# A change to a kernel

A Trainium2 kernel in raw Bass. Each change is traced through the code before it is run; then its result is given, and at the end why.

## The inputs

From the reference program:

~~~python
kernel_name = 'mk_conv_attn_hybrid_d2_conv_nhwc256_r4_ff904c'
~~~

The reference program's inputs, by name, type and shape:

~~~text
x: float32 [2, 16, 16, 64]
L0_conv_in_proj_w: float32 [64, 256]
L0_conv_conv_w: float32 [128, 128, 3, 3]
L0_conv_conv_b: float32 [128]
L0_conv_xproj_w: float32 [192, 128]
L0_conv_dt_w: float32 [4, 128, 16]
L0_conv_dt_b: float32 [4, 128]
L0_conv_A_logs: float32 [4, 128, 16]
L0_conv_Ds: float32 [4, 128]
L0_conv_out_proj_w: float32 [128, 64]
L1_attn_Wq: float32 [64, 64]
L1_attn_bq: float32 [64]
L1_attn_Wk: float32 [64, 64]
L1_attn_bk: float32 [64]
L1_attn_Wv: float32 [64, 64]
L1_attn_bv: float32 [64]
L1_ffn_router_w: float32 [8, 64]
L1_ffn_w1: float32 [8, 682, 64]
L1_ffn_w2: float32 [8, 64, 682]
L1_ffn_w3: float32 [8, 682, 64]
~~~

## The kernel

This version passes the check below. Parts that the changes do not touch are left out, as marked.

~~~python
import concourse.bass as bass
from concourse import mybir
from contextlib import ExitStack
FP32 = mybir.dt.float32
BF16 = mybir.dt.bfloat16
FP32R = mybir.dt.float32r
ALU = mybir.AluOpType
ACT = mybir.ActivationFunctionType
AX = mybir.AxisListType
B, H, W, C = 2, 16, 16, 64
L = H * W
T = B * L
P = 128
NT = T // P
D = 2 * C
N = 16
R = 16
K = 4
G = 32
E = 8
HID = 682
# ... lines 22 to 27 stand in the diff
NEG = -1.0e30
def hybrid_kernel(nc, x_grp, x_chan, x_tok, in_proj, conv_w, conv_b, xproj, dt_wb, a_logs, d_skip,
                  out_proj, w_qkv, w_router, w_up, w_down, out):
    ctx = ExitStack()
    with ctx:
        def sb(name, shape, dt=FP32):
            return ctx.enter_context(nc.sbuf_tensor(name, shape, dt))
        def sem(name):
            return ctx.enter_context(nc.semaphore(name))
        ps = ctx.enter_context(nc.psum_tensor("ps", [P, 8, 512], FP32))
        xg = sb("xg", [B * G, 2 * L])
        xc = sb("xc", [C, T])
        xt = sb("xt", [P, NT, C])
        w_in = sb("w_in", [C, 2 * D])
# ... lines 42 to 49 stand in the diff
        dsk = sb("dsk", [D, K])
        w_out = sb("w_out", [D, C])
        wqkv = sb("wqkv", [C + 1, 3, C])
        w_rt = sb("w_rt", [C, E])
        wraw = sb("wraw", [2 * C, 2, 2, 2, HID])
        wup = sb("wup", [2 * C, 2, 2, 2, HID], FP32R)
        wdn = sb("wdn", [P, 2, 2, HT, C])
        ident = sb("ident", [P, P])
        flip = sb("flip", [D, D])
        sel_row = sb("sel_row", [3 * 2 * N, 2 * N], BF16)
        sel_grp = sb("sel_grp", [B * G, B, G, 2])
        band = sb("band", [P, 2, L])
        rank = sb("rank", [P, E])
        st_g = sb("st_g", [B * G, 6])
        mr_g = sb("mr_g", [B * G, 2])
        sd_g = sb("sd_g", [B * G, 1])
        mr_c = sb("mr_c", [C, B, 2])
        xn = sb("xn", [C, T])
        xpad = sb("xpad", [D, B, H + 2, W + 2])
# ... lines 69 to 84 stand in the diff
        wnext = rings[:].rearrange("p r n -> p (r n)")[:, 0:2 * 4 * HID].bitcast(FP32R).rearrange(
            "p (s a b h) -> p s a b h", s=2, a=2, b=2)
        yg = sb("yg", [D, T])
        t1 = sb("t1", [P, NT, C])
        t2 = sb("t2", [P, NT, C])
# ... lines 90 to 97 left out
        tnT = sb("tnT", [C + 1, T])
        qT = sb("qT", [C, T])
        kT = sb("kT", [C, T])
# ... lines 101 to 109 left out
        fT = sb("fT", [C, T])
        fh = sb("fh", [P, T], FP32R)
        fl = sb("fl", [P, T], FP32R)
# ... lines 113 to 125 left out
        si = sb("si", [P, 2, T])
        gl = sb("gl", [P, 4, T])
        ysb = sb("ysb", [P, T])
# ... lines 129 to 131 left out
        warm = sb("warm", [1, 1])
        x_in, xt_in, win_in, conv_in, prm_in, qkv_in, out_in = (
            sem(n) for n in ("x_in", "xt_in", "win_in", "conv_in", "prm_in", "qkv_in", "out_in"))
        raw_in = [sem(f"raw_in{i}") for i in range(2)]
        down_in = [sem(f"down_in{i}") for i in range(2)]
        slot_ready = [sem(f"slot_ready{i}") for i in range(2)]
        w_rounded, w_split, fT_kept = (sem(n) for n in ("w_rounded", "w_split", "fT_kept"))
        stored = sem("stored")
# ... lines 140 to 158 stand in the diff
        y_ready, yg_ready, op_ready = (sem(n) for n in ("y_ready", "yg_ready", "op_ready"))
        ve_ready, sdt_ready, tn_ready, tnT_ready, tnT_kept = (
            sem(n) for n in ("ve_ready", "sdt_ready", "tn_ready", "tnT_ready", "tnT_kept"))
        qk_ready, v_ready, q_kept, k_kept, v_kept, s_ready, mx_ready, pr_ready = (
            sem(n) for n in ("qk_ready", "v_ready", "q_kept", "k_kept", "v_kept", "s_ready",
                             "mx_ready", "pr_ready"))
        prT_ready, prT_kept_a, prT_kept_d, o_ready = (
            sem(n) for n in ("prT_ready", "prT_kept_a", "prT_kept_d", "o_ready"))
        fT_ready, lo_ready, lsub_ready, le_ready = (
            sem(n) for n in ("fT_ready", "lo_ready", "lsub_ready", "le_ready"))
        up_ready, silu_ready, glu_ready, down_done, y_kept, yT_ready, y_added, res_ready = (
            sem(n) for n in ("up_ready", "silu_ready", "glu_ready", "down_done", "y_kept", "yT_ready",
                             "y_added", "res_ready"))
        block = ctx.enter_context(nc.Block())
        def wait(eng, s, value):
            if isinstance(value, int) and value <= 0:
                return
# ... lines 176 to 188 stand in the diff
            sp.dma_start(xg[:], x_grp).then_inc(x_in, 16)
            sp.dma_start(xc[:], x_chan).then_inc(x_in, 16)
            sp.dma_start(w_in[:], in_proj).then_inc(win_in, 16)
            sp.dma_start(w_conv[:], conv_w).then_inc(conv_in, 16)
# ... lines 193 to 196 left out
            def load_raw(pair):
                for half in range(2):
                    sp.dma_start(wraw[half * C:(half + 1) * C, pair % 2],
                                 w_up[:, 2 * pair:2 * pair + 2]).then_inc(raw_in[pair % 2], 16)
# ... lines 201 to 213 left out
            for pair in range(2, PAIRS):
                sp.wait_ge(w_split, pair - 1)
                sp.wait_ge(up_ready, STEPS * (pair - 1))
                sp.dma_start(wup[:, pair % 2].rearrange("p a b h -> p (a b h)").bitcast(FP32),
# ... lines 218 to 224 left out
        def _(pool):
            done = [0]
            def step(ins):
                done[0] += 1
                ins.then_inc(pool_step, 1)
            def wait_steps():
                pool.wait_ge(pool_step, done[0])
            step(nc.gpsimd.memset(sel_grp[:], 0.0))
# ... lines 233 to 238 stand in the diff
            step(nc.gpsimd.affine_select(out=ident[:], in_=ident[:], compare_op=ALU.not_equal, fill=1.0,
                                         base=0, pattern=[[-1, P]], channel_multiplier=1))
            step(nc.gpsimd.affine_select(out=flip[:], in_=flip[:], compare_op=ALU.not_equal, fill=1.0,
                                         base=1 - D, pattern=[[1, D]], channel_multiplier=1))
            for part in range(3):
# ... lines 244 to 254 stand in the diff
            step(nc.gpsimd.iota(rank[:], pattern=[[-1, E]], base=E, channel_multiplier=0,
                                allow_small_or_imprecise_dtypes=True))
            for sign in (1, -1):
                wait_steps()
# ... lines 259 to 279 stand in the diff
                nc.gpsimd.tensor_tensor(to[C:2 * C, pair % 2], wraw[C:2 * C, pair % 2],
                                        to[C:2 * C, pair % 2].bitcast(FP32), ALU.subtract
                                        ).then_inc(slot_ready[pair] if pair < 2 else w_split, 1)
                if pair < 2:
                    pool.wait_ge(slot_ready[pair], 1)
                else:
                    pool.wait_ge(w_split, pair - 1)
        @block.scalar
        def _(act):
            act.dma_start(b_conv[:], conv_b).then_inc(prm_in, 16)
# ... lines 290 to 300 stand in the diff
                last = nc.scalar.activation(xpad[:, b, 1:H + 1, 1:W + 1],
                                            ps[:, 0, b * L:(b + 1) * L].rearrange("p (h w) -> p h w", h=H), ACT.Copy)
# ... lines 303 to 340 stand in the diff
                    col = BODY * i + q
                    nc.scalar.activation(da[:, q, :, 1:L],
                                         delta[:, k % 2, :].rearrange("p (b l) -> p b l", b=B)[:, :, 1:L], ACT.Exp,
                                         scale=a_neg[:, bass.ds(k * N + col, 1)]).then_inc(da_ready, 1)
                    if q % 2:
# ... lines 346 to 363 stand in the diff
            nc.scalar.activation(v[:], ps[:, 4, 0:NT * C].rearrange("p (t c) -> p t c", t=NT), ACT.Copy).then_inc(v_kept, 1)
            act.wait_ge(mx_ready, 1)
# ... lines 366 to 380 stand in the diff
                        S = 2 * STEPS * it + STEPS * half + s
                        rows = HW if s // 2 < HT - 1 else HID - (HT - 1) * HW
                        act.wait_ge(up_ready, S + 1)
                        act.wait_ge(glu_ready, S + 2)
                        nc.scalar.activation(si[0:rows, s % 2, :], ps[0:rows, BANK_H + 2 * (s % 3), :],
                                             ACT.Silu).then_inc(silu_ready, 1)
                        if half == 1 and s == 3:
                            act.wait_ge(down_done, 2 + HT * (2 * it + 1))
                            nc.scalar.activation(ysb[:], ps[:, BANK_O, :], ACT.Copy).then_inc(y_kept, 1)
                act.wait_ge(down_done, 2 + HT * (2 * it + 2))
                act.wait_ge(yT_ready, 2 * it + 1)
                nc.scalar.activation(ysb[:], ps[:, BANK_O + 1, :], ACT.Copy).then_inc(y_kept, 1)
        @block.vector
        def _(dve):
            done = [0]
            def chain(ins):
# ... lines 397 to 409 stand in the diff
            dve.wait_ge(mrc_ready, 1)
            nc.vector.tensor_copy(mr_c[:], ps[0:C, 7, 0:2 * B].rearrange("p (b s) -> p b s", b=B)).then_inc(mrc_copied, 1)
            dve.wait_ge(mrc_copied, 1)
            for b in range(B):
# ... lines 414 to 474 stand in the diff
            dve.wait_ge(op_ready, 1)
            dve.wait_ge(xt_in, 16)
            def over(ap, n):
                return ap.unsqueeze(2).broadcast_to([P, NT, n])
            def layer_norm(src, turn):
                for t in range(NT):
                    chain(nc.vector.bn_stats(st[:, t, :], src[:, t, :]))
                for t in range(NT):
                    chain(nc.vector.bn_aggr(mv[:, t, :], st[:, t, :]))
                chain(nc.vector.tensor_scalar(ve[:], mv[:, :, 1], 1e-5, None, ALU.add))
                nc.vector.tensor_tensor(dm[:], src[:], over(mv[:, :, 0], C), ALU.subtract).then_inc(ve_ready, 1)
                dve.wait_ge(ve_ready, turn)
                dve.wait_ge(sdt_ready, turn)
                chain(nc.vector.reciprocal(rs[:], sd[:]))
                if turn == 1:
                    normed = nc.vector.tensor_tensor(tn[:], dm[:], over(rs[:], C), ALU.mult)
                else:
                    normed = nc.vector.tensor_tensor(tn2[:], dm[:].unsqueeze(2).broadcast_to([P, NT, 2, C]),
                                                     rs[:].unsqueeze(2).unsqueeze(3).broadcast_to([P, NT, 2, C]), ALU.mult)
                normed.then_inc(tn_ready, 1)
            chain(nc.vector.tensor_tensor(t1[:], xt[:], ps[:, 0, 0:NT * C].rearrange("p (t c) -> p t c", t=NT), ALU.add))
# ... lines 496 to 501 left out
            for b in range(B):
                dve.wait_ge(s_ready, b + 1)
                chain(nc.vector.tensor_tensor(sc[:, 2 * b:2 * b + 2, :],
                                              ps[:, 5 + b, :].rearrange("p (t l) -> p t l", t=2), band[:], ALU.add))
            chain(nc.vector.tensor_reduce(mx[:], sc[:], AX.X, ALU.max))
            nc.vector.tensor_scalar(nm[:], mx[:], -(C ** -0.5), None, ALU.mult).then_inc(mx_ready, 1)
# ... lines 508 to 510 left out
            chain(nc.vector.reciprocal(rsum[:], sums[:]))
            dve.wait_ge(o_ready, 1)
            chain(nc.vector.tensor_tensor(ov[:], ps[:, 7, 0:NT * C].rearrange("p (t c) -> p t c", t=NT), over(rsum[:], C), ALU.mult))
            chain(nc.vector.tensor_tensor(t2[:], t1[:], ov[:], ALU.add))
# ... lines 515 to 520 left out
            nc.vector.tensor_tensor(fl[:], ps[:, 2, :], fh[:].bitcast(FP32), ALU.subtract).then_inc(glu_ready, 1)
            dve.wait_ge(lo_ready, 2)
            lps = ps[:, 7, 0:NT * E].rearrange("p (t e) -> p t e", t=NT)
            chain(nc.vector.tensor_reduce(g1[:], lps, AX.X, ALU.max))
            nc.vector.tensor_tensor(lo[:], lps, over(g1[:], E), ALU.subtract).then_inc(lsub_ready, 1)
            dve.wait_ge(le_ready, 1)
            chain(nc.vector.tensor_reduce(g2[:], le[:], AX.X, ALU.add))
            chain(nc.vector.reciprocal(g3[:], g2[:]))
            chain(nc.vector.tensor_tensor(pb[:], le[:], over(g3[:], E), ALU.mult))
            ranks = rank[:].unsqueeze(1).broadcast_to([P, NT, E])
            def pick_largest(src, top, one_hot):
                chain(nc.vector.tensor_reduce(top[:], src[:], AX.X, ALU.max))
                chain(nc.vector.tensor_tensor(key[:], src[:], over(top[:], E), ALU.is_equal))
                chain(nc.vector.tensor_tensor(key[:], key[:], ranks, ALU.mult))
                chain(nc.vector.tensor_reduce(g1[:], key[:], AX.X, ALU.max))
                chain(nc.vector.tensor_tensor(one_hot[:], key[:], over(g1[:], E), ALU.is_equal))
            pick_largest(pb, m1, oh1)
            chain(nc.vector.scalar_tensor_tensor(pb2[:], oh1[:], -4.0, pb[:], ALU.mult, ALU.add))
            pick_largest(pb2, m2, oh2)
            chain(nc.vector.tensor_tensor(g2[:], m1[:], m2[:], ALU.add))
            chain(nc.vector.tensor_scalar(g2[:], g2[:], 1e-9, None, ALU.add))
            chain(nc.vector.reciprocal(g3[:], g2[:]))
            chain(nc.vector.tensor_tensor(oh1[:], oh1[:], oh2[:], ALU.add))
            chain(nc.vector.tensor_tensor(pb[:], pb[:], over(g3[:], E), ALU.mult))
            chain(nc.vector.tensor_tensor(gate[:], oh1[:], pb[:], ALU.mult))
            with nc.vector.Fori(0, PAIRS // 2) as it:
                def add_pair(half):
                    pair = 2 * it + half
                    dve.wait_ge(yT_ready, pair + 1)
                    g_ap = gate[:, :, bass.ds(2 * pair, 2)].unsqueeze(3).broadcast_to([P, NT, 2, C])
                    nc.vector.tensor_tensor(gy[:], ps[:, BANK_O + half, :].rearrange("p (t e c) -> p t e c", t=NT, e=2),
                                            g_ap, ALU.mult).then_inc(y_added, 1)
                    dve.wait_ge(y_added, 2 * pair + 2)
                    nc.vector.tensor_tensor(acc[:], acc[:], gy[:], ALU.add).then_inc(y_added, 1)
                    dve.wait_ge(y_added, 2 * pair + 3)
                for half in range(2):
                    for s in range(STEPS):
# ... lines 558 to 561 left out
                        nc.vector.tensor_tensor(gl[0:rows, s % 4, :], ps[0:rows, BANK_H + 2 * (s % 3) + 1, :],
                                                si[0:rows, s % 2, :], ALU.mult).then_inc(glu_ready, 1)
                        if half == 1 and s == 5:
                            add_pair(0)
                add_pair(1)
            nc.vector.tensor_tensor(res[:], acc[:, :, 0, :], acc[:, :, 1, :], ALU.add).then_inc(res_ready, 1)
# ... lines 568 to 574 stand in the diff
            last.then_inc(mrc_ready, 1)
            pe.wait_ge(xn_ready, B)
            pe.wait_ge(win_in, 16)
            for half in range(2):
                nc.tensor.matmul(ps[:, half, :], w_in[:, half * D:(half + 1) * D], xn[:], start=True,
                                 stop=True).then_inc(xi_ready, 1)
            pe.wait_ge(xi_padded, B)
            pe.wait_ge(conv_in, 16)
            for tap in range(TAPS):
                last = nc.tensor.matmul(ps[:, 2, :], w_conv[:, tap, :],
# ... lines 585 to 649 stand in the diff
                last = nc.tensor.matmul(ps[:, 0, t * C:(t + 1) * C], yg[:, t * P:(t + 1) * P], w_out[:], start=True, stop=True)
            last.then_inc(op_ready, 1)
            pe.wait_ge(tn_ready, 1)
            for t in range(NT):
                last = nc.tensor.matmul(ps[0:C, 1, t * P:(t + 1) * P], tn[:, t, :], ident[:], start=True, stop=True)
            last.then_inc(tnT_ready, 1)
# ... lines 656 to 659 left out
            for t in range(NT):
                last = nc.tensor.matmul(ps[:, 4, t * C:(t + 1) * C], tnT[:, t * P:(t + 1) * P], wqkv[:, 2, :], start=True, stop=True)
            last.then_inc(v_ready, 1)
            pe.wait_ge(q_kept, 1)
            pe.wait_ge(k_kept, 1)
            for b in range(B):
                for t in (2 * b, 2 * b + 1):
                    last = nc.tensor.matmul(ps[:, 5 + b, (t % 2) * L:(t % 2 + 1) * L], qT[:, t * P:(t + 1) * P],
                                            kT[:, b * L:(b + 1) * L], start=True, stop=True)
                last.then_inc(s_ready, 1)
            for t in range(NT):
                pe.wait_ge(pr_ready, t + 1)
                for kt in range(2):
                    at = ((t % 2) * 2 + kt) * P
                    last = nc.tensor.matmul(ps[:, t // 2, at:at + P], pr[:, t, kt * P:(kt + 1) * P], ident[:], start=True, stop=True)
                if t % 2:
                    last.then_inc(prT_ready, 1)
# ... lines 677 to 679 left out
            for t in range(NT):
                for kt in range(2):
                    last = nc.tensor.matmul(ps[:, 7, t * C:(t + 1) * C], prT[:, t, kt, :], v[:, 2 * (t // 2) + kt, :],
                                            start=(kt == 0), stop=(kt == 1))
            last.then_inc(o_ready, 1)
            pe.wait_ge(tn_ready, 2)
            for t in range(NT):
                last = nc.tensor.matmul(ps[:, 2, t * P:(t + 1) * P],
                                        tn2[:, t].rearrange("p a c -> p (a c)"), ident[:], start=True, stop=True)
            last.then_inc(fT_ready, 1)
# ... lines 690 to 693 left out
            with nc.tensor.Fori(0, PAIRS // 2) as it:
                def ups(half, s):
# ... lines 696 to 699 left out
                    for which in range(2):
                        for part, rest in ((fh, False), (fl, True)):
                            last = nc.tensor.matmul(ps[0:rows, BANK_H + 2 * (s % 3) + which, :],
                                                    wup[:, half, e, which, j * HW:j * HW + rows], part[:],
                                                    start=not rest, stop=rest)
                    last.then_inc(up_ready, 1)
                def downs(half, j):
# ... lines 707 to 710 left out
                    for e in range(2):
                        last = nc.tensor.matmul(ps[e * C:(e + 1) * C, BANK_O + half, :], wdn[0:rows, half, e, j, :],
                                                gl[0:rows, (2 * j + e) % 4, :], start=(j == 0), stop=(j == HT - 1))
                    last.then_inc(down_done, 1)
                def turn_pair(half):
                    pe.wait_ge(y_kept, 2 * it + half + 1)
                    for t in range(NT):
                        last = nc.tensor.matmul(ps[:, BANK_O + half, t * P:(t + 1) * P], ysb[:, t * P:(t + 1) * P],
                                                ident[:], start=True, stop=True)
                    last.then_inc(yT_ready, 1)
# ... lines 721 to 769 left out
~~~

## The check

Each version is built for the chip and then run in the instruction-level simulator with its race detector on. The run must end, and the outputs must be finite and agree with the reference within bounds. A version can fail by a data race, a semaphore race, a deadlock, NaN or inf, wrong values, a read of memory that it has not written, or a refusal by the build. The simulator fills memory that was never written with NaN and refuses most reads of bytes that still belong to an earlier tile.

## Change 1, to the kernel above

~~~diff
--- before.py
+++ after.py
@@ -22,6 +22,7 @@
 HT = -(-HID // P)
 HW = -(-HID // HT)
 BODY = 4
+LAG = 3
 PAIRS = E // 2
 STEPS = 2 * HT
 TAPS = 9
@@ -42,8 +43,8 @@
         w_conv = sb("w_conv", [D, TAPS, D])
         b_conv = sb("b_conv", [D, 1])
         w_xp = sb("w_xp", [D, K // 2, 2 * R + 4 * N])
-        w_rep = sb("w_rep", [D, K, 3 * 2 * N + R])
-        w_dt = sb("w_dt", [P, K, D])
+        w_rep = sb("w_rep", [D, K, 3 * 2 * N])
+        w_dt = sb("w_dt", [2 * R + 1, K, D])
         a_log = sb("a_log", [D, K * N])
         a_exp = sb("a_exp", [D, K * N])
         a_neg = sb("a_neg", [D, K * N])
@@ -69,16 +70,15 @@
         zs = sb("zs", [D, T])
         u = sb("u", [D, K, T])
         d_diag = sb("d_diag", [D, K, D])
-        pf = sb("pf", [P, K, T])
-        bc = sb("bc", [3 * 2 * N, K, T], BF16)
-        r1 = sb("r1", [3 * 2 * N, T])
-        ab = sb("ab", [D, T])
-        ex = sb("ex", [D, T])
-        lg = sb("lg", [D, T])
+        dtr = sb("dtr", [2 * R + 1, K // 2, T])
+        bc = sb("bc", [3 * 2 * N, 2, T], BF16)
+        minus = sb("minus", [3 * 2 * N, 2 * 3 * 2 * N], BF16)
+        ex = sb("ex", [D, 2, T])
+        lg = sb("lg", [D, 2, T])
         cr = sb("cr", [D, T])
-        sm = sb("sm", [D, T])
         delta = sb("delta", [D, 2, T])
         du = sb("du", [D, 2, T])
+        bdu = sb("bdu", [D, 2, T])
         rings = sb("rings", [D, 4, BODY * T])
         da = rings[:, 0].rearrange("p (q b l) -> p q b l", q=BODY, b=B)
         hs, cs, hc = (rings[:, r].rearrange("p (q t) -> p q t", q=BODY) for r in (1, 2, 3))
@@ -140,19 +140,19 @@
         pool_step = sem("pool_step")
         dve_step = sem("dve_step")
         warm_set = sem("warm_set")
-        act_step = sem("act_step")
         pad_zero = sem("pad_zero")
-        ones_set = sem("ones_set")
+        dtr_set = sem("dtr_set")
         da_zero = sem("da_zero")
         sd_ready, mr_ready, mrc_ready, mrc_copied, xn_ready = (
             sem(n) for n in ("sd_ready", "mr_ready", "mrc_ready", "mrc_copied", "xn_ready"))
         flip_ready = sem("flip_ready")
-        xi_ready, xi_padded, conv_ready, u_ready, z_done, proj_ready, proj_kept, hi_ready = (
-            sem(n) for n in ("xi_ready", "xi_padded", "conv_ready", "u_ready", "z_done", "proj_ready",
-                             "proj_kept", "hi_ready"))
+        xi_ready, xi_padded, conv_ready, u_ready, z_done = (
+            sem(n) for n in ("xi_ready", "xi_padded", "conv_ready", "u_ready", "z_done"))
+        dtr_ready, dtr_kept, proj_ready, rest_ready, part_kept = (
+            sem(n) for n in ("dtr_ready", "dtr_kept", "proj_ready", "rest_ready", "part_kept"))
         aexp_ready, aneg_ready, diag_ready = (sem(n) for n in ("aexp_ready", "aneg_ready", "diag_ready"))
-        dt_ready, log_ready, bc_ready, delta_ready, du_ready = (
-            sem(n) for n in ("dt_ready", "log_ready", "bc_ready", "delta_ready", "du_ready"))
+        dt_ready, abs_ready, ex_ready, log_ready, delta_ready, du_ready = (
+            sem(n) for n in ("dt_ready", "abs_ready", "ex_ready", "log_ready", "delta_ready", "du_ready"))
         b_ready, b_used, c_ready, c_kept, da_ready, scanned, weighted, summed = (
             sem(n) for n in ("b_ready", "b_used", "c_ready", "c_kept", "da_ready", "scanned",
                              "weighted", "summed"))
@@ -176,13 +176,13 @@
             eng.wait_ge(s, value)
         def states_loop(eng, body):
             for k in range(K):
-                if k == 0:
-                    body(0, 0)
-                yield k
-                with eng.Fori(1 if k == 0 else 0, N // BODY) as i:
+                body(k, 0)
+                with eng.Fori(1, N // BODY - 1) as i:
                     body(k, i)
-        BANK_B, BANK_X, BANK_C, BANK_Y, BANK_DT = 0, 2, 4, 6, 7
-        PROJ_BANKS = (0, 1, 3, 5)
+                body(k, N // BODY - 1)
+        BANK_B, BANK_XP, BANK_C, BANK_Y, BANKS_DT = 0, 2, 4, 6, (7, 3)
+        BANKS_DTR = (5, 1)
+        PRM_IN = 16 * 8
         BANK_H, BANK_O = 0, 6
         @block.sync
         def _(sp):
@@ -233,6 +233,7 @@
             step(nc.gpsimd.memset(ident[:], 0.0))
             step(nc.gpsimd.memset(sel_row[:], 0.0))
             step(nc.gpsimd.memset(flip[:], 0.0))
+            step(nc.gpsimd.memset(minus[:], 0.0))
             wait_steps()
             step(nc.gpsimd.affine_select(out=sel_grp[:], in_=sel_grp[:], compare_op=ALU.not_equal, fill=1.0,
                                          base=0, pattern=[[-G, B], [-1, G], [0, 2]], channel_multiplier=1))
@@ -244,11 +245,17 @@
                 wait_steps()
                 step(nc.gpsimd.affine_select(out=sel_row[:], in_=sel_row[:], compare_op=ALU.not_equal, fill=1.0,
                                              base=-2 * N * part, pattern=[[-1, 2 * N]], channel_multiplier=1))
-            pool.wait_ge(prm_in, 16 * 6)
+            wait_steps()
+            step(nc.gpsimd.affine_select(out=minus[:], in_=minus[:], compare_op=ALU.not_equal, fill=-1.0,
+                                         base=0, pattern=[[0, 2], [-1, 6 * N]], channel_multiplier=1))
+            wait_steps()
+            step(nc.gpsimd.affine_select(out=minus[:], in_=minus[:], compare_op=ALU.is_ge, fill=0.0,
+                                         base=-2 * N, pattern=[[-2 * N, 2], [0, 6 * N]], channel_multiplier=1))
+            pool.wait_ge(prm_in, PRM_IN)
             for k in range(K):
                 half, odd = k // 2, k % 2
-                for col, row in [(0, 2 * R + N * odd), (N, 2 * R + 2 * N + N * odd), (6 * N, R * odd)]:
-                    for copy in range(3 if col < 6 * N else 1):
+                for col, row in [(0, 2 * R + N * odd), (N, 2 * R + 2 * N + N * odd)]:
+                    for copy in range(3):
                         at = col + 2 * N * copy
                         step(nc.gpsimd.tensor_copy(w_rep[:, k, at:at + N], w_xp[:, half, row:row + N]))
             step(nc.gpsimd.memset(band[:], 0.0))
@@ -259,21 +266,20 @@
                 step(nc.gpsimd.affine_select(out=band[:], in_=band[:], compare_op=ALU.is_ge, fill=NEG, base=3,
                                              pattern=[[-sign * P, 2], [sign, L]], channel_multiplier=-sign))
             def body(k, i):
-                for half in range(2):
-                    n = k * N + BODY * i + 2 * half
-                    two = slice(2 * half, 2 * half + 2)
-                    wait(pool, scanned, n + 2)
-                    wait(pool, c_kept, k * N // 2 + BODY // 2 * i + half + 1)
-                    wait(pool, summed, k * N // 2 + BODY // 2 * i + half - 1)
-                    nc.gpsimd.tensor_tensor(hc[:, two], hs[:, two], cs[:, two], ALU.mult).then_inc(weighted, 1)
-            for _ in states_loop(nc.gpsimd, body):
-                pass
-            pool.wait_ge(weighted, K * N // 2)
+                for q in range(BODY):
+                    n = k * N + BODY * i + q
+                    wait(pool, scanned, n + 1)
+                    if q % 2 == 0:
+                        wait(pool, c_kept, k * N // 2 + BODY // 2 * i + q // 2 + 1)
+                    wait(pool, summed, n - BODY + 1)
+                    nc.gpsimd.tensor_tensor(hc[:, q], hs[:, q], cs[:, q], ALU.mult).then_inc(weighted, 1)
+            states_loop(nc.gpsimd, body)
+            pool.wait_ge(weighted, K * N)
             for pair in range(PAIRS):
                 to = wup if pair < 2 else wnext
                 pool.wait_ge(raw_in[pair % 2], 32 * (pair // 2 + 1))
                 if pair == 2:
-                    pool.wait_ge(summed, K * N // 2)
+                    pool.wait_ge(y_ready, 1)
                 if pair >= 2:
                     nc.gpsimd.tensor_copy(to[:, pair % 2], wraw[:, pair % 2]).then_inc(w_rounded, 1)
                 pool.wait_ge(w_rounded, pair + 1)
@@ -290,11 +296,16 @@
             act.dma_start(w_xp[:], xproj).then_inc(prm_in, 16)
             act.dma_start(a_log[:], a_logs).then_inc(prm_in, 16)
             act.dma_start(dsk[:], d_skip).then_inc(prm_in, 16)
-            act.dma_start(w_dt[3 * 2 * N:3 * 2 * N + R + 1], dt_wb).then_inc(prm_in, 16)
-            act.wait_ge(warm_set, 1)
+            act.wait_ge(warm_set, 2)
+            for odd in range(2):
+                act.dma_start(w_dt[odd * R:(odd + 1) * R].rearrange("r (h o) d -> r h o d", o=2)[:, :, odd],
+                              dt_wb[0:R].rearrange("r (h o) d -> r h o d", o=2)[:, :, odd]).then_inc(prm_in, 16)
+            act.dma_start(w_dt[2 * R:2 * R + 1], dt_wb[R:R + 1]).then_inc(prm_in, 16)
             act.dma_start(warm[:], conv_b[0:1]).then_inc(prm_in, 16)
+            nc.scalar.preload_act_table_set("sqrt_and_others")
             act.wait_ge(dve_step, 3)
             nc.scalar.activation(sd_g[:], mr_g[:, 1:2], ACT.Sqrt).then_inc(sd_ready, 1)
+            nc.scalar.preload_act_table_set("silu_and_others")
             act.wait_ge(xi_ready, 1)
             act.wait_ge(pad_zero, 1)
             for b in range(B):
@@ -303,38 +314,49 @@
                 last.then_inc(xi_padded, 1)
             act.wait_ge(xi_ready, 2)
             nc.scalar.activation(zs[:], ps[:, 1, :], ACT.Silu).then_inc(z_done, 1)
-            act.wait_ge(prm_in, 16 * 6)
+            act.wait_ge(prm_in, PRM_IN)
             act.wait_ge(conv_ready, 1)
             nc.scalar.activation(u[:, 0, :], ps[:, 2, :], ACT.Silu, bias=b_conv[:]).then_inc(u_ready, 1)
-            for k, bank in ((2, 2), (1, 4), (3, 4)):
-                if k == 1:
-                    act.wait_ge(flip_ready, 1)
-                src, dst = ps[:, bank, :], u[:, k, :]
-                if k // 2:
-                    src = src.rearrange("p (b h w) -> p b w h", b=B, h=H)
-                    dst = dst.rearrange("p (b w h) -> p b w h", b=B, w=W)
-                if k == 2:
-                    nc.scalar.activation(dst, src, ACT.Silu, bias=b_conv[:]).then_inc(u_ready, 1)
+            def by_columns(ap, inner):
+                return ap.rearrange(f"p (b {inner}) -> p b w h", b=B, h=H, w=W)
+            nc.scalar.activation(by_columns(u[:, 2, :], "w h"), by_columns(ps[:, 2, :], "h w"), ACT.Silu,
+                                 bias=b_conv[:]).then_inc(u_ready, 1)
+            nc.scalar.preload_act_table_set("exp_and_others")
+            nc.scalar.activation(a_exp[:], a_log[:], ACT.Exp).then_inc(aexp_ready, 1)
+            def keep_dtr(half):
+                act.wait_ge(dtr_ready, half + 1)
+                nc.scalar.activation(dtr[0:2 * R, half, :], ps[0:2 * R, BANKS_DTR[half], :], ACT.Copy).then_inc(dtr_kept, 1)
+            def keep_part(k, part):
+                if isinstance(part, int) and part == 0:
+                    act.wait_ge(proj_ready, k + 1)
                 else:
-                    nc.scalar.activation(dst, src, ACT.Copy).then_inc(u_ready, 1)
-            nc.scalar.activation(a_exp[:], a_log[:], ACT.Exp).then_inc(aexp_ready, 1)
-            for k in range(K):
-                act.wait_ge(proj_ready, k + 1)
-                if k == 0:
-                    act.wait_ge(ones_set, 1)
-                nc.scalar.activation(pf[0:6 * N + R, k, :], ps[0:6 * N + R, PROJ_BANKS[k], :],
-                                     ACT.Copy).then_inc(proj_kept, 1)
-                act.wait_ge(proj_kept, k + 1)
-                nc.scalar.activation(bc[:, k, :], pf[0:6 * N, k, :], ACT.Copy).then_inc(hi_ready, 1)
-            def softplus_parts(k):
+                    act.wait_ge(rest_ready, 2 * k + part)
+                nc.scalar.activation(bc[:, k % 2, :], ps[0:6 * N, BANK_XP if k else BANK_B, :], ACT.Copy).then_inc(part_kept, 1)
+            def exp_part(k):
                 act.wait_ge(dt_ready, k + 1)
-                nc.scalar.activation(ab[:], ps[:, BANK_DT, :], ACT.Abs).then_inc(act_step, 1)
-                act.wait_ge(act_step, 2 * k + 1)
-                nc.scalar.activation(ex[:], ab[:], ACT.Exp, scale=-1.0).then_inc(act_step, 1)
-                act.wait_ge(act_step, 2 * k + 2)
-                nc.scalar.activation(lg[:], ex[:], ACT.Ln, bias=1.0).then_inc(log_ready, 1)
-            softplus_parts(0)
+                nc.scalar.activation(ex[:, k % 2, :], ps[:, BANKS_DT[k % 2], :], ACT.Abs).then_inc(abs_ready, 1)
+                act.wait_ge(abs_ready, k + 1)
+                nc.scalar.activation(ex[:, k % 2, :], ex[:, k % 2, :], ACT.Exp, scale=-1.0).then_inc(ex_ready, 1)
+            def log_part(k):
+                act.wait_ge(ex_ready, k + 1)
+                nc.scalar.activation(lg[:, k % 2, :], ex[:, k % 2, :], ACT.Ln, bias=1.0).then_inc(log_ready, 1)
+            keep_dtr(0)
+            keep_part(0, 0)
+            exp_part(0)
+            exp_part(1)
+            nc.scalar.preload_act_table_set("natural_log")
+            keep_part(0, 1)
+            log_part(0)
+            log_part(1)
+            keep_part(0, 2)
+            nc.scalar.preload_act_table_set("exp_and_others")
+            act.wait_ge(flip_ready, 1)
+            nc.scalar.activation(u[:, 1, :], ps[:, 4, :], ACT.Copy).then_inc(u_ready, 1)
+            nc.scalar.activation(by_columns(u[:, 3, :], "w h"), by_columns(ps[:, 4, :], "h w"), ACT.Copy).then_inc(u_ready, 1)
+            keep_dtr(1)
             def body(k, i):
+                if isinstance(i, int) and i == 0:
+                    act.wait_ge(delta_ready, k + 1)
                 for q in range(BODY):
                     n = k * N + BODY * i + q
                     wait(act, scanned, n - BODY + 1)
@@ -346,18 +368,24 @@
                         g = k * N // 2 + BODY // 2 * i + q // 2
                         two = slice(q - 1, q + 1)
                         act.wait_ge(c_ready, g + 1)
-                        wait(act, weighted, g - 1)
+                        wait(act, weighted, k * N + BODY * i + q - BODY + 1)
                         nc.scalar.activation(cs[:, two], ps[:, BANK_C:BANK_C + 2, :], ACT.Copy).then_inc(c_kept, 1)
+                    if q == 1 and k + 1 < K and not (isinstance(i, int) and i == N // BODY - 1):
+                        keep_part(k + 1, i)
+                    if k == 1 and isinstance(i, int) and i == 0 and q in (0, 2):
+                        exp_part(2 + q // 2)
+                if k == 1 and isinstance(i, int) and i == 0:
+                    nc.scalar.preload_act_table_set("natural_log")
+                    log_part(2)
+                    log_part(3)
+                    nc.scalar.preload_act_table_set("exp_and_others")
             act.wait_ge(aneg_ready, 1)
-            act.wait_ge(delta_ready, 1)
             act.wait_ge(da_zero, 1)
-            for k in states_loop(nc.scalar, body):
-                if k + 1 < K:
-                    softplus_parts(k + 1)
-                if k:
-                    act.wait_ge(delta_ready, k + 1)
+            states_loop(nc.scalar, body)
+            nc.scalar.preload_act_table_set("sqrt_and_others")
             act.wait_ge(ve_ready, 1)
             nc.scalar.activation(sd[:], ve[:], ACT.Sqrt).then_inc(sdt_ready, 1)
+            nc.scalar.preload_act_table_set("exp_and_others")
             act.wait_ge(qk_ready, 1)
             nc.scalar.activation(qT[:], ps[0:C, 2, :], ACT.Copy).then_inc(q_kept, 1)
             act.wait_ge(v_ready, 1)
@@ -366,15 +394,18 @@
             for t in range(NT):
                 nc.scalar.activation(pr[:, t, :], sc[:, t, :], ACT.Exp, bias=nm[:, t:t + 1], scale=C ** -0.5,
                                      accum_out=sums[:, t:t + 1]).then_inc(pr_ready, 1)
+            nc.scalar.preload_act_table_set("sqrt_and_others")
             act.wait_ge(prT_ready, 1)
             nc.scalar.activation(prT[:, 0:2], ps[:, 0, :], ACT.Copy).then_inc(prT_kept_a, 1)
             act.wait_ge(ve_ready, 2)
             nc.scalar.activation(sd[:], ve[:], ACT.Sqrt).then_inc(sdt_ready, 1)
+            nc.scalar.preload_act_table_set("exp_and_others")
             act.wait_ge(fT_ready, 1)
             act.wait_ge(glu_ready, 3)
             nc.scalar.activation(fT[:], ps[0:C, 2, :], ACT.Copy).then_inc(fT_kept, 1)
             act.wait_ge(lsub_ready, 1)
             nc.scalar.activation(le[:], lo[:], ACT.Exp).then_inc(le_ready, 1)
+            nc.scalar.preload_act_table_set("silu_and_others")
             with nc.scalar.Fori(0, PAIRS // 2) as it:
                 for half in range(2):
                     for s in range(STEPS):
@@ -397,13 +428,14 @@
                 done[0] += 1
                 ins.then_inc(dve_step, 1)
                 dve.wait_ge(dve_step, done[0])
+            nc.vector.memset(w_dt[0:2 * R], 0.0).then_inc(warm_set, 1)
+            nc.vector.memset(warm[:], 0.0).then_inc(warm_set, 1)
             dve.wait_ge(x_in, 32)
             chain(nc.vector.bn_stats(st_g[:], xg[:]))
             chain(nc.vector.bn_aggr(mr_g[:], st_g[:]))
             chain(nc.vector.tensor_scalar(mr_g[:, 1:2], mr_g[:, 1:2], 1e-5, None, ALU.add))
-            nc.vector.memset(warm[:], 0.0).then_inc(warm_set, 1)
             nc.vector.memset(xpad[:], 0.0).then_inc(pad_zero, 1)
-            nc.vector.memset(pf[6 * N:P], 1.0).then_inc(ones_set, 1)
+            nc.vector.memset(dtr[2 * R:2 * R + 1], 1.0).then_inc(dtr_set, 1)
             nc.vector.memset(da[:, :, :, 0:1], 0.0).then_inc(da_zero, 1)
             dve.wait_ge(sd_ready, 1)
             nc.vector.reciprocal(mr_g[:, 1:2], sd_g[:]).then_inc(mr_ready, 1)
@@ -414,61 +446,69 @@
                 last = nc.vector.tensor_scalar(xn[:, b * L:(b + 1) * L], xc[:, b * L:(b + 1) * L], mr_c[:, b, 0:1],
                                                mr_c[:, b, 1:2], ALU.subtract, ALU.mult)
                 last.then_inc(xn_ready, 1)
-            dve.wait_ge(prm_in, 16 * 6)
-            dve.wait_ge(pool_step, 6)
+            dve.wait_ge(prm_in, PRM_IN)
+            dve.wait_ge(pool_step, 7)
             for k in range(K):
                 nc.vector.tensor_scalar(d_diag[:, k, :], ident[:], dsk[:, k:k + 1], None,
                                         ALU.mult).then_inc(diag_ready, 1)
             dve.wait_ge(aexp_ready, 1)
             nc.vector.tensor_scalar(a_neg[:], a_exp[:], -1.0, None, ALU.mult).then_inc(aneg_ready, 1)
-            def split_and_softplus(k):
-                dve.wait_ge(hi_ready, k + 1)
-                chain(nc.vector.tensor_tensor(r1[:], pf[0:6 * N, k, :], bc[:, k, :], ALU.subtract))
-                nc.vector.tensor_copy(bc[2 * N:4 * N, k, :], r1[2 * N:4 * N, :]).then_inc(bc_ready, 1)
-                chain(nc.vector.tensor_copy(bc[4 * N:6 * N, k, :], r1[4 * N:6 * N, :]))
-                nc.vector.tensor_tensor(bc[4 * N:6 * N, k, :], r1[4 * N:6 * N, :], bc[4 * N:6 * N, k, :],
-                                        ALU.subtract).then_inc(bc_ready, 1)
-                dve.wait_ge(log_ready, k + 1)
-                chain(nc.vector.tensor_scalar(cr[:], ex[:], 1.0, -1.0, ALU.add, ALU.add))
-                chain(nc.vector.tensor_tensor(sm[:], ex[:], cr[:], ALU.subtract))
-                chain(nc.vector.tensor_tensor(cr[:], sm[:], lg[:], ALU.add))
-                nc.vector.scalar_tensor_tensor(delta[:, k % 2, :], ps[:, BANK_DT, :], 0.0, cr[:], ALU.max,
-                                               ALU.add).then_inc(delta_ready, 1)
-                dve.wait_ge(delta_ready, k + 1)
-                dve.wait_ge(u_ready, K)
-                nc.vector.tensor_tensor(du[:, k % 2, :], delta[:, k % 2, :], u[:, k, :], ALU.mult).then_inc(du_ready, 1)
-                dve.wait_ge(du_ready, k + 1)
+            def step(ins):
+                done[0] += 1
+                ins.then_inc(dve_step, 1)
+                return done[0]
+            def prepare(k, part, marks):
+                if part == 0:
+                    dve.wait_ge(ex_ready, k + 1)
+                    marks["e"] = step(nc.vector.tensor_scalar(cr[:], ex[:, k % 2, :], 1.0, -1.0, ALU.add, ALU.add))
+                elif part == 1:
+                    dve.wait_ge(dve_step, marks["e"])
+                    marks["rounding"] = step(nc.vector.tensor_tensor(cr[:], ex[:, k % 2, :], cr[:], ALU.subtract))
+                elif part == 2:
+                    dve.wait_ge(dve_step, marks["rounding"])
+                    dve.wait_ge(log_ready, k + 1)
+                    marks["log1p"] = step(nc.vector.tensor_tensor(cr[:], cr[:], lg[:, k % 2, :], ALU.add))
+                else:
+                    dve.wait_ge(dve_step, marks["log1p"])
+                    nc.vector.scalar_tensor_tensor(delta[:, k % 2, :], ps[:, BANKS_DT[k % 2], :], 0.0, cr[:], ALU.max,
+                                                   ALU.add).then_inc(delta_ready, 1)
+                    dve.wait_ge(delta_ready, k + 1)
+                    dve.wait_ge(u_ready, K if k else 1)
+                    nc.vector.tensor_tensor(du[:, k % 2, :], delta[:, k % 2, :], u[:, k, :], ALU.mult).then_inc(du_ready, 1)
             def body(k, i):
+                marks = {} if isinstance(i, int) and i == (0, N // BODY - 1, 0, -1)[k] else None
+                if isinstance(i, int) and i == 0:
+                    dve.wait_ge(du_ready, k + 1)
                 def times_b(q):
                     n = k * N + BODY * i + q
                     dve.wait_ge(b_ready, n + 1)
                     wait(dve, scanned, n - 1)
-                    nc.vector.tensor_tensor(ps[:, BANK_X + q % 2, :], ps[:, BANK_B + q % 2, :], du[:, k % 2, :],
+                    nc.vector.tensor_tensor(bdu[:, q % 2, :], ps[:, BANK_B + q % 2, :], du[:, k % 2, :],
                                             ALU.mult).then_inc(b_used, 1)
                 def scan(q):
                     n = k * N + BODY * i + q
                     dve.wait_ge(da_ready, n + 1)
                     dve.wait_ge(b_used, n + 1)
-                    wait(dve, weighted, k * N // 2 + BODY // 2 * i + q // 2 - 1)
+                    wait(dve, weighted, n - BODY + 1)
                     nc.vector.tensor_tensor_scan(hs[:, q, :], da[:, q].rearrange("p b l -> p (b l)"),
-                                                 ps[:, BANK_X + q % 2, :], 0.0, ALU.mult, ALU.add).then_inc(scanned, 1)
+                                                 bdu[:, q % 2, :], 0.0, ALU.mult, ALU.add).then_inc(scanned, 1)
                 times_b(0)
                 for q in range(1, BODY):
                     times_b(q)
                     scan(q - 1)
+                    if marks is not None:
+                        prepare(k + 1, q - 1, marks)
+                if marks is not None:
+                    prepare(k + 1, BODY - 1, marks)
                 scan(BODY - 1)
-            split_and_softplus(0)
-            for k in states_loop(nc.vector, body):
-                if k:
-                    pass
-                if k + 1 < K and k == 0:
-                    split_and_softplus(1)
-                elif k + 1 < K:
-                    split_and_softplus(k + 1)
-                if k == 1:
-                    for pair in range(2):
-                        dve.wait_ge(raw_in[pair], 32)
-                        nc.vector.tensor_copy(wup[:, pair], wraw[:, pair]).then_inc(w_rounded, 1)
+                if k == 2 and isinstance(i, int) and i in (0, 3):
+                    pair = i // 3
+                    dve.wait_ge(raw_in[pair], 32)
+                    nc.vector.tensor_copy(wup[:, pair], wraw[:, pair]).then_inc(w_rounded, 1)
+            first_marks = {}
+            for part in range(BODY):
+                prepare(0, part, first_marks)
+            states_loop(nc.vector, body)
             dve.wait_ge(y_ready, 1)
             dve.wait_ge(z_done, 1)
             nc.vector.tensor_tensor(yg[:], ps[:, BANK_Y, :], zs[:], ALU.mult).then_inc(yg_ready, 1)
@@ -568,7 +608,7 @@
         @block.tensor
         def _(pe):
             pe.wait_ge(mr_ready, 1)
-            pe.wait_ge(pool_step, 5)
+            pe.wait_ge(pool_step, 6)
             for b in range(B):
                 last = nc.tensor.matmul(ps[0:C, 7, 2 * b:2 * b + 2], sel_grp[:, b].rearrange("p g c -> p (g c)"),
                                         mr_g[:], start=True, stop=True)
@@ -585,65 +625,83 @@
                                         xpad[:, :, tap // 3:tap // 3 + H, tap % 3:tap % 3 + W],
                                         start=(tap == 0), stop=(tap == TAPS - 1))
             last.then_inc(conv_ready, 1)
-            pe.wait_ge(pool_step, 10 + 7 * K)
-            pe.wait_ge(u_ready, 1)
-            nc.tensor.matmul(ps[:, 4, :], flip[:], u[:, 0, :], start=True, stop=True).then_inc(flip_ready, 1)
-            pe.wait_ge(z_done, 1)
-            for k in range(K):
-                pe.wait_ge(u_ready, 1 if k < 2 else 2)
-                nc.tensor.matmul(ps[0:6 * N + R, PROJ_BANKS[k], :], w_rep[:, k, :],
-                                 u[:, 2 * (k // 2), :], start=True, stop=True).then_inc(proj_ready, 1)
+            def dt_rows(half):
+                nc.tensor.matmul(ps[0:2 * R, BANKS_DTR[half], :], w_xp[:, half, 0:2 * R], u[:, 2 * half, :], start=True,
+                                 stop=True).then_inc(dtr_ready, 1)
+            def project(k):
+                nc.tensor.matmul(ps[0:6 * N, BANK_XP if k else BANK_B, :], w_rep[:, k, :], u[:, 2 * (k // 2), :], start=True,
+                                 stop=True).then_inc(proj_ready, 1)
+            def take_off(k, part):
+                pe.wait_ge(part_kept, 3 * k + part)
+                nc.tensor.matmul(ps[0:6 * N, BANK_XP if k else BANK_B, :], minus[:, bass.ds(6 * N * part - 6 * N, 6 * N)],
+                                 bc[:, k % 2, :], start=False, stop=True, skip_group_check=True).then_inc(rest_ready, 1)
             def dt_product(k):
-                pe.wait_ge(proj_kept, k + 1)
-                if k == 0:
-                    pe.wait_ge(ones_set, 1)
-                    pe.wait_ge(mrc_copied, 1)
-                    pe.wait_ge(prm_in, 16 * 6)
-                else:
-                    pe.wait_ge(delta_ready, k)
-                nc.tensor.matmul(ps[:, BANK_DT, :], w_dt[6 * N:6 * N + R + 1, k, :], pf[6 * N:6 * N + R + 1, k, :],
+                if k > 1:
+                    pe.wait_ge(delta_ready, k - 1)
+                nc.tensor.matmul(ps[:, BANKS_DT[k % 2], :], w_dt[:, k, :], dtr[:, k // 2, :],
                                  start=True, stop=True).then_inc(dt_ready, 1)
             def skip(k):
-                nc.tensor.matmul(ps[:, BANK_Y, :], d_diag[:, k, :], u[:, k, :], start=(k == 0), stop=(k == K - 1))
-            def sum_states(half, g):
-                wait(pe, weighted, g + 1)
-                for q in range(2):
-                    last = nc.tensor.matmul(ps[:, BANK_Y, :], ident[:], hc[:, 2 * half + q, :], start=False, stop=False)
-                last.then_inc(summed, 1)
+                nc.tensor.matmul(ps[:, BANK_Y, :], d_diag[:, k, :], u[:, k, :], start=(k == 0), stop=False)
+            def sum_state(q, n):
+                wait(pe, weighted, n + 1)
+                last_state = isinstance(n, int) and n == K * N - 1
+                nc.tensor.matmul(ps[:, BANK_Y, :], ident[:], hc[:, q % BODY, :], start=False,
+                                 stop=last_state).then_inc(y_ready if last_state else summed, 1)
             def body(k, i):
-                for half in range(2):
-                    g = k * N // 2 + BODY // 2 * i + half
-                    for q in (2 * half, 2 * half + 1):
-                        n = k * N + BODY * i + q
-                        wait(pe, b_used, n - 1)
-                        nc.tensor.matmul(ps[:, BANK_B + q % 2, :],
-                                         sel_row[:, bass.ds(BODY * i + q, 1)].broadcast_to([6 * N, D]),
-                                         bc[:, k, :], start=True, stop=True).then_inc(b_ready, 1)
-                    wait(pe, c_kept, g)
-                    for q in (2 * half, 2 * half + 1):
-                        last = nc.tensor.matmul(ps[:, BANK_C + q % 2, :],
-                                                sel_row[:, bass.ds(N + BODY * i + q, 1)].broadcast_to([6 * N, D]),
-                                                bc[:, k, :], start=True, stop=True)
-                    last.then_inc(c_ready, 1)
-                    if not (isinstance(i, int) and i == 0 and k == 0):
-                        sum_states(half, g - 2)
+                peeled = i if isinstance(i, int) else None
+                if peeled == 0:
+                    pe.wait_ge(part_kept, 3 * (k + 1))
+                for q in range(BODY):
+                    n = k * N + BODY * i + q
+                    wait(pe, b_used, n - 1)
+                    nc.tensor.matmul(ps[:, BANK_B + q % 2, :],
+                                     sel_row[:, bass.ds(BODY * i + q, 1)].broadcast_to([6 * N, D]),
+                                     bc[:, k % 2, :], start=True, stop=True).then_inc(b_ready, 1)
+                    if q % 2 == 0:
+                        wait(pe, c_kept, k * N // 2 + BODY // 2 * i + q // 2)
+                        for p in (q, q + 1):
+                            last = nc.tensor.matmul(ps[:, BANK_C + p % 2, :],
+                                                    sel_row[:, bass.ds(N + BODY * i + p, 1)].broadcast_to([6 * N, D]),
+                                                    bc[:, k % 2, :], start=True, stop=True)
+                        last.then_inc(c_ready, 1)
+                    if not (isinstance(n, int) and n < LAG):
+                        sum_state(q - LAG, n - LAG)
+                    if q == 0 and k + 1 < K:
+                        if peeled == 0:
+                            if k:
+                                pe.wait_ge(part_kept, 3 * (k + 1))
+                            project(k + 1)
+                        elif peeled is None:
+                            take_off(k + 1, i)
+                    if peeled == N // BODY - 1:
+                        if k == 0 and q < 2:
+                            dt_product(2 + q)
+                        if k in (1, 2) and q == 0:
+                            skip(2 * k - 1)
+            pe.wait_ge(u_ready, 1)
+            pe.wait_ge(prm_in, PRM_IN)
+            dt_rows(0)
+            pe.wait_ge(pool_step, 13 + 6 * K)
+            project(0)
+            pe.wait_ge(dtr_kept, 1)
+            pe.wait_ge(dtr_set, 1)
+            pe.wait_ge(mrc_copied, 1)
             dt_product(0)
+            dt_product(1)
+            take_off(0, 1)
             pe.wait_ge(diag_ready, K)
+            nc.tensor.matmul(ps[:, 4, :], flip[:], u[:, 0, :], start=True, stop=True).then_inc(flip_ready, 1)
+            take_off(0, 2)
+            pe.wait_ge(u_ready, 2)
+            pe.wait_ge(z_done, 1)
+            dt_rows(1)
+            skip(0)
+            skip(2)
+            pe.wait_ge(dtr_kept, 2)
             pe.wait_ge(u_ready, K)
-            skip(0)
-            skip(1)
-            skip(2)
-            pe.wait_ge(proj_kept, K)
-            pe.wait_ge(bc_ready, 2)
-            for k in states_loop(nc.tensor, body):
-                if k + 1 < K:
-                    dt_product(k + 1)
-                if k:
-                    pe.wait_ge(bc_ready, 2 * (k + 1))
-            sum_states(0, K * N // 2 - 2)
-            sum_states(1, K * N // 2 - 1)
-            nc.tensor.matmul(ps[:, BANK_Y, :], d_diag[:, K - 1, :], u[:, K - 1, :], start=False,
-                             stop=True).then_inc(y_ready, 1)
+            states_loop(nc.tensor, body)
+            for n in range(K * N - LAG, K * N):
+                sum_state(n, n)
             pe.wait_ge(yg_ready, 1)
             pe.wait_ge(out_in, 16)
             for t in range(NT):
~~~

### Trace

Step 1. Hunks in order.
- LAG = 3 is new. w_rep loses R columns; w_dt becomes [33,K,D].
- pf, r1, ab and sm go. dtr, minus and bdu are new; bc, ex and lg become two-slot.
- Semaphores are renamed (dtr_*, rest_ready, part_kept, abs_ready, ex_ready).
- states_loop becomes a plain function: body(k,0), Fori over 1 and 2, body(k,3). Banks: B 0-1, XP 2, C 4-5, Y 6, DT 7 and 3, DTR 5 and 1.
- Pool: minus is built, w_rep gets 6 copies per k, and the weighting is per state.
- ACT: split w_dt DMAs, table preloads, keep_dtr/keep_part/exp_part/log_part.
- DVE: early memsets, `prepare` in four parts, bdu in SBUF, weight rounding inside body.
- PE: project/take_off residues in PSUM, per-state sums lagging by 3, y_ready on the last sum.

Step 2. Constants. prm_in: b_conv, w_xp, a_log, dsk, two odd halves, the bias row and warm make 8, which is PRM_IN = 128. Pool steps: 5 memsets, sel_grp 6, ident 7, flip 8, sel_row 11, minus 13, then 6 per k. The waits 6, 7 and 13+6K name sel_grp, ident and the last w_rep copy. warm_set 2 follows the w_dt memset and the warm memset, so the DMAs into w_dt[0:32] follow the zeros; row 32 comes from its own DMA.

Step 3. Space. Removed per partition: pf 8 KiB, r1, ab and sm 6 KiB, half of bc 2 KiB. Added: dtr 4 KiB, ex and lg 4 KiB, bdu 4 KiB, minus 384 bytes. The total falls.

Step 4. Is minus right? The first select puts -1 where p - m = 0 in each of two blocks of 96 columns. The second keeps p - 32 - 32h >= 0. Block 0 takes off rows 32..95, block 1 rows 64..95. keep_part 0 stores hi in all rows; take_off 1 leaves x - hi in rows 32 and up; keep_part 1 stores mid there; take_off 2 leaves the rest in rows 64 and up. bc ends as hi, mid, lo. wait_steps stands before each select. The two-dim pattern covers 192 elements of a flat 192-column operand; the printed lines show no rule against that.

Step 5. Do the accumulations survive? project has start=True, take_off start=False onto the same 96 partitions. By the Trainium skill's PSUM page a start matmul clears its own 2 KiB bank only. Between project(k+1) and take_off(k+1,2) nothing else writes bank 2; for k = 0, bank 0 is not written by B until `pe.wait_ge(part_kept, 3 * (k + 1))`. Bank 6 gets start only at skip(0), and y_ready sits on n = 63 with stop. skip 0, 2, 1, 3 each occur once.

Step 6. Bank reuse before the loop. Bank 0: xi_padded B precedes project(0). Bank 1: z_done precedes dt_rows(1), and dtr_kept 2 precedes B(1). Bank 2: conv is read by u0 and u2; u_ready K precedes project(1). Bank 4: flip is read by u1 and u3; u_ready K covers it. Bank 5: dtr_kept. Bank 7: mrc_copied. Bank 3 is first used by dt_product(1). All are ordered.

Step 7. Does the preamble wait in a circle? PE: dt_rows(0), project(0), dtr_kept 1, dt 0 and 1, take_off(0,1) on part_kept 1, flip, take_off(0,2) on part_kept 2. ACT: keep_dtr(0), keep_part(0,0), exp 0 and 1, keep_part(0,1) on rest_ready 1, logs, keep_part(0,2) on rest_ready 2, flip_ready, copies, keep_dtr(1). Each ACT wait names an earlier PE instruction and the reverse. DVE's prepare(0) needs u_ready 1 only. No circle.

Step 8. dt_product(2) and (3) at k=0, i=3, q=0 and 1 wait delta_ready 1 and 2. Is 2 given only later in the same trip, behind times_b(2)? The tuple is `(0, N // BODY - 1, 0, -1)[k]`: prepare(1) runs at k=0, i=0; prepare(2) at k=1, i=3; prepare(3) at k=2, i=0. delta_ready 2 therefore comes three trips earlier.

Step 9. ACT at k=1, i=0 runs exp_part(2) and (3): dt_ready 3 and 4 were issued in k=0. ex[0], ex[1], lg[0] and lg[1] are overwritten; their DVE readers precede delta_ready 1 and 2, which PE waited on before dt_ready 3 and 4. prepare(2) writes delta[0] after scans that needed k=1 da, so ACT's k=0 reads are over. prepare(3) writes delta[1] after scan(2) of k=2, likewise. ACT's delta_ready k+1 at i=0 is met from the preceding k.

Step 10. Loop by hand, n = 16k+4i+q. B(n) waits b_used n-1, so times_b(n-2) has left that bank. times_b waits scanned n-1, so scan n-2 has left bdu's slot. scan waits weighted n-3, so Pool n-4 has left hs's slot. Pool waits summed n-3, so sum n-4 has left hc's slot. The cs copy at odd q waits weighted n-3, so its older occupants n-5 and n-4 are read. da waits scanned n-3. Slot (q-3)%4 is that of n-3. Trip one: sums 0..2 are skipped, q=3 sums 0; the tail sums 61, 62 and 63.

Step 11. Can lag 3 stall? PE at q=0 (say n=16) waits weighted 14: Pool 13 needs scan 13 and c_kept of pair 12-13. Scan 13 needs times_b(14), whose B is already issued. At even q, C waits the previous copy, which needs da(n-1), scan n-5 and Pool n-5; all precede. ACT's keep_part at q=1 waits for project or take_off issued after q=0's sum, which needs nothing past ACT's q=1 copy. Open edges all point backwards.

Step 12. Counts of the split: keep_part(1,1) waits rest_ready 3, the third take_off; take_off(1,1) waits part_kept 4, the first copy after three; part 2 gives 4 and 5. At k=3 nothing is projected. bc[(k+1)%2] is overwritten only after proj_ready k+2, behind all k-1 matmuls in PE order.

Step 13. dt values: dtr rows 0..15 and 16..31 hold both directions, the zeros of w_dt mask the other one, and row 32 is the ones (dtr_set). k = 2h+odd matches the "(h o)" split. by_columns keeps the old source and destination orders. cr is reused only after delta_ready.

Step 14. Weight rounding at k=2, i=0 and 3 gives w_rounded 1 and 2, before Pool's need. wnext overlays rings after y_ready 1, which follows the last sum and hence the last scan and weighting. Table sets: Abs and Exp under exp_and_others, Copy as filler; the Trainium skill does not say whether the names "silu_and_others" and "natural_log" exist for the preload call.

Step 15. No fault was found. The riskiest access is PE's reading of bc[:, k%2] after ACT's three rewrites interleaved with the loop; `pe.wait_ge(part_kept, 3 * (k + 1))` closes it. The remaining doubt is builder checks on the preloads and the minus pattern. The forecast is a pass.

Verdict before the run: it passes the check (chance of passing: 79 in 100).

### Result

The version passed the check.

## Why change 1 passed

A near version deadlocked:

~~~text
DeadlockException: Deadlock detected!
simulate(): machine quiescent with 7 timeline(s) still parked — deadlock:
  The program has branches, so an instruction said to be still to come may never run.
  Core 0: PL is stuck at I-464 (TensorCopy, kernel.py:284): summed (Sem155) is 63 and must be >= 64. Everything found on this core that adds to it has run; PE I-2538 (Matmult, kernel.py:648) is the last in program order.
  Core 0: PE is stuck at I-2953 (FusedRegOps, just before kernel.py:760): slot_ready0 (Sem111) is 1 and must be >= 17. SP I-80 (DMACopy, kernel.py:217) would add 16, but comes 1 instruction after I-79, where SP is stuck.
[cut]
~~~

From that version to this one:

~~~diff
--- before.py
+++ after.py
@@ -280,5 +280,5 @@
                 pool.wait_ge(raw_in[pair % 2], 32 * (pair // 2 + 1))
                 if pair == 2:
-                    pool.wait_ge(summed, K * N)
+                    pool.wait_ge(y_ready, 1)
                 if pair >= 2:
                     nc.gpsimd.tensor_copy(to[:, pair % 2], wraw[:, pair % 2]).then_inc(w_rounded, 1)
~~~

The weakest point is the hand-over at the end of the state sums. Pool now weights one state at a time, and PE sums one at a time with `.then_inc(y_ready if last_state else summed, 1)`. With K*N = 64, states 0 to 62 raise `summed` and state 63 raises `y_ready`, so `summed` ends at 63.

Before Pool writes `wnext`, which overlays `rings`, it waits `pool.wait_ge(y_ready, 1)`. That line is both reachable and late enough: the last sum waits `weighted` 64, so every scan and weighting is over.

The near version differs only there, with `pool.wait_ge(summed, K * N)`. Its message shows the count: "summed (Sem155) is 63 and must be >= 64", with everything that adds to it already run. Pool parks before the copy for pair 2. PE then stands at `slot_ready0`, 1 of 17; the missing 16 come from SP's DMA I-80, behind I-79 where SP is stuck. That is likely the wait on `w_split`, which only Pool raises; the printed message does not name it.

The rule comes from code and message: a wait must not exceed the sum of the increments its semaphore receives.

On a chip. No chip run of this version is shown, and a pass in the simulator leaves that open.

The trace in hindsight. Steps 5 and 14 decide this place: "y_ready sits on n = 63 with stop", and the overlay comes "after y_ready 1". Neither says that `summed` therefore stops at 63, the near version's fault. Step 10's slot distances and step 12's counts recompute as written.

Step 7 is false in "needs u_ready 1 only": `prepare(0, ...)` also waits `ex_ready` 1 and `log_ready` 1, both from earlier ACT work, so there is still no circle. Step 9 is false for k = 0 in "met from the preceding k": there `delta_ready` 1 comes from the `first_marks` calls before the loop.

The pass settles step 14's doubt about the preload names and step 4's about the `minus` pattern, as far as build and simulator go.

To carry over. When the last increment of a counted series is moved to another semaphore, recount the old one's final value and check each wait on the full count, here a wait by Pool far after the loop.
